# A change to a kernel

A Trainium2 kernel in raw Bass. Each change is traced through the code before it is run; then its result is given, and at the end why.

## The inputs

From the reference program:

~~~python
kernel_name = 'mk_metaformer_d2_conv_nhwc256_r4_540b03'
~~~

The reference program's inputs, by name, type and shape:

~~~text
x: float32 [8, 32, 32, 64]
L0_conv_gamma: float32 []
L0_ffn_gate_w: float32 [64, 16]
L0_ffn_gate_b: float32 [16]
L0_ffn_w1: float32 [16, 64, 128]
L0_ffn_w2: float32 [16, 64, 128]
L0_ffn_w3: float32 [16, 128, 64]
L1_conv_kernel: float32 [3, 3, 64, 64]
L1_ffn_W_gat: float32 [64, 16]
L1_ffn_att_src: float32 [4, 4]
L1_ffn_att_dst: float32 [4, 4]
L1_ffn_b_gat: float32 [16]
L1_ffn_ln_gamma: float32 [16]
L1_ffn_ln_beta: float32 [16]
L1_ffn_W1: float32 [4, 64, 128]
L1_ffn_b1: float32 [4, 128]
L1_ffn_W2: float32 [4, 128, 64]
L1_ffn_b2: float32 [4, 64]
L1_ffn_edge_index: int32 [2, 262144]
~~~

## The kernel

This version passes the check below. Parts that the changes do not touch are left out, as marked.

~~~python
import itertools
import math
from contextlib import ExitStack
import concourse.bass as bass
from concourse import mybir
F32 = mybir.dt.float32
BF16 = mybir.dt.bfloat16
I32 = mybir.dt.int32
U32 = mybir.dt.uint32
ALU = mybir.AluOpType
ACT = mybir.ActivationFunctionType
X = mybir.AxisListType.X
P = 128
B, HW_, C = 8, 1024, 64
# ... lines 15 to 26 left out
LAP = 3
ROW = 24
HEADS, NE = 4, 4
Q = HEADS * (NE + 1)
# ... lines 31 to 34 left out
        self.engine, self.sem, self.n = engine, sem, 0
# ... lines 36 to 53 left out
def wait_apart(engine, sem, value, spare):
    register, met, least = spare
    engine.reg_mov(register, value)
    engine.wait_ge(met, least)
    engine.wait_ge(sem, register)
# ... lines 59 to 237 left out
        nth = self.HALF_ROUNDS * (4 * stage + q) + r
# ... lines 239 to 247 left out
        nth = self.HALF_ROUNDS * (4 * stage + q) + r
# ... lines 249 to 290 left out
    def vector(self, dve, st, y, x, nth, y_ready, meanwhile=None):
# ... lines 292 to 301 left out
        self.engine, self.sem, self.i, self.per, self.n = engine, sem, i, per, 0
# ... lines 303 to 333 left out
def two_weights(dve, st, a, name, out, tops, masks, gap, gap_exp, gap_ready, exp_ready, nth=0):
    G, K = out.shape[1], out.shape[2]
# ... lines 336 to 359 left out
        self.G, self.K = G, K
# ... lines 361 to 371 left out
        G, K = self.G, self.K
# ... lines 373 to 387 left out
        self.K, self.H = w1.shape[0], w1.shape[2]
# ... lines 389 to 420 left out
    K, H, ws, u3 = weights.K, weights.H, weights.ws, weights.u3
# ... lines 422 to 464 left out
        before = a.sb("before", [P, K])
# ... lines 466 to 929 left out
GROUPS = 4
GB = T // GROUPS
GC = GB * HEADS
# ... lines 933 to 1058 left out
        self.K, self.H = W1.shape[0], W1.shape[2]
# ... lines 1060 to 1078 left out
    S = 32
# ... lines 1080 to 1320 left out
BATCHES = 3
STRAY_STEPS = 31
def graph(nc, last_weights, att_src, att_dst, b1, W2, b2, stacks, eo, ident, upper, keys_dram, table, starts, ad_sb, sums,
          tops, times, b_gat, ln_gamma, ln_beta, x_sb, out_dram):
    REST = starts.REST
    K, H, wgs, us = last_weights.K, last_weights.H, last_weights.wgs, last_weights.us
# ... lines 1327 to 1330 left out
    with ExitStack() as ctx:
# ... lines 1332 to 1364 left out
        SEQ = LAP * GROUPS
# ... lines 1366 to 1384 left out
        stray_term = a.sb("stray_term", [P, Q])
# ... lines 1386 to 1390 left out
        blocks = [work[:, n * half_words:(n + 1) * half_words].bitcast(BF16).rearrange("p (t n) -> p t n", n=P)
                  for n in range(GROUPS + 2)]
        hot_last, hot = blocks[0:BATCHES], blocks[2:]
        last_i = h_sb.rearrange("p t k -> p (t k)").bitcast(I32)
        stride, span = 4 * K * C, BATCHES * GB
        eo_pairs = eo[:, :, :].rearrange("p t k -> p (t k)").bitcast(BF16).rearrange("p (w two) -> p w two", two=2)
        last_n16, last_b16 = (eo_pairs.rearrange("p (g w) two -> p g w two", w=stride)[:, :, n * span:(n + 1) * span, :]
                              for n in range(2))
        spent = [v[:, :].bitcast(F32) for v in stacks]
        weighted = spent[0][:, 0:TB * K * C].rearrange("p (t e c) -> p t e c", t=TB, e=K)
        added2 = spent[0][:, TB * K * C:TB * K * C + TB * 2 * C].rearrange("p (t e c) -> p t e c", t=TB, e=2)
        vec = a.sb("vec", [P, 3, F])
        last_row = a.sb("last_row", [P, ROW])
        absent = a.sb("absent", [P, T])
        used = 0
        def take(*shape):
            nonlocal used
            words = math.prod(shape)
            used += words
            v = spent[1][:, used - words:used]
            if len(shape) == 1:
                return v
            names = "abc"[:len(shape)]
            return v.rearrange(f"p ({' '.join(names)}) -> p {' '.join(names)}", **dict(zip(names, shape)))
        shared, top = take(TP, HEADS), take(TP, HEADS)
        gaps, exps = take(2, TP, HEADS), take(2, TP, HEADS)
        part3, total, inverse = take(TP, Q), take(TP, Q), take(TP, HEADS)
        agg, scores, gate = take(TP, F), take(TP, NE), take(TP, NE)
        order, chosen, others = take(NE), take(TP, NE), take(TP, NE)
        best, gap2, gap2_exp = take(TP), take(TP), take(TP)
        masks, firsts = [take(TP, NE) for _ in range(2)], [take(TP) for _ in range(2)]
        shares = [take(TP) for _ in range(2)]
        norm = Norm(a, "norm", TP, F, 1e-5, take(TP, F))
        carved = 0
        def carve(words):
            nonlocal carved
            carved += words
            return work[:, carved - words:carved]
        stray_hot_n, stray_hot_b, stray_hotT = carve(P), carve(T), carve(2 * P)
        same, later_same, apart = carve(P), carve(P), carve(P)
        choice = carve(2 * T * HEADS).rearrange("p (n t h) -> p n t h", n=2, h=HEADS)
        score_wide = carve(HEADS * P).rearrange("p (h e) -> p h e", h=HEADS)
        joined = carve(HEADS * P).rearrange("p (h e) -> p h e", h=HEADS)
        found_wide = carve(T * (HEADS + 1)).rearrange("p (t h) -> p t h", t=T)
        term_wide = carve(T * Q).rearrange("p (t q) -> p t q", t=T)
        new_tops, kept_tops, stray_fall, stray_decay = (
            carve(T * HEADS).rearrange("p (t h) -> p t h", t=T) for _ in range(4))
        hotT = [a.sb(f"hotT{n}", [P, GB * P], BF16) for n in range(2)]
        hot_block = [hotT[n // 2][:, n % 2 * GB * T:(n % 2 + 1) * GB * T].rearrange("p (t b) -> p t b", b=T)
                     for n in range(BATCHES)]
        raw = a.sb("raw", [P, GB, HEADS])
        score = a.sb("score", [P, GB, HEADS])
        fresh = [a.sb(f"fresh{n}", [GC, 2, P]) for n in range(2)]
        high = a.sb("high", [GC, P])
        ends = a.sb("ends", [GC, P])
        left = a.sb("left", [P, GC])
        end_parts = a.sb("end_parts", [P, 3, GC], BF16)
        none = a.sb("none", [P, GB])
        found = a.sb("found", [P, GB, HEADS])
        now = a.sb("now", [P, GC])
        fall = a.sb("fall", [P, GC])
        decay = a.sb("decay", [P, GB, HEADS])
        left2 = a.sb("left2", [P, GC])
        now_parts = a.sb("now_parts", [P, 3, GC], BF16)
        gap = a.sb("gap", [P, GC])
        weight = a.sb("weight", [P, GB, HEADS])
        term = last_weights.left[:, 0:GB * Q]
        term_parts = a.sb("term_parts", [P, 3, GB * Q], BF16)
        feats = a.ps("feats", [P, 2, 512])
        h1 = a.ps("h1", [H, 2, G])
        acc = a.ps("acc", [P, 2, G])
        back = a.ps("back", [P, 4, K * C])
        node_ps, keys_ps = feats[:, 0, :], feats[:, 1, :]
        hot_ps = [h1[:, n, :] for n in range(2)]
        side, chain = acc[:, 0, :], acc[:, 1, :]
        back_flat = back[:, :, :].rearrange("p q c -> p (q c)")
        spread_ps = back_flat[0:GC, 0:2 * K * C]
        times_ps = keys_ps[:, 384:384 + T]
        stray_ps, pick_ps, wide_ps = h1[:, 0, :], h1[:, 1, :], acc[:, 0, :]
        stray_sum_ps = acc[:, 1, :], back_flat[:, 0:2 * K * C], back_flat[:, 2 * K * C:4 * K * C]
# ... lines 1471 to 1477 stand in the diff
        stored = a.sem("rows_stored")
        h1_ready = a.sem("h1_ready")
        h1_read = a.sem("h1_read")
        hidden_read = a.sem("hidden_read")
        acc_read = a.sem("acc_read")
        back_ready = a.sem("back_ready")
        added = a.sem("added")
        marks = {}
        numbered = a.sem("numbered")
        first = a.sem("first_steps")
        first_lap_steps = a.sem("first_lap_steps")
        final_steps = a.sem("final_lap_steps")
        steps = a.sem("steps")
        at_ready = a.sem("at_ready")
        keys_in = a.sem("keys_in")
        keys_turned = a.sem("keys_turned")
        src_ready = a.sem("src_ready")
        rows_in = [[a.sem(f"rows_in{n}_{g}") for g in range(GROUPS)] for n in range(LAP)]
        rows_read = a.sem("rows_read")
        flags_ready = a.sem("flags_ready")
        hot_ready = a.sem("hot_ready")
        hot_turned = a.sem("hot_turned")
        hot_copied = a.sem("hot_copied")
        side_ready = a.sem("side_ready")
        last_made = a.sem("last_made")
        last_ready = a.sem("last_ready")
        score_ready = a.sem("score_ready")
        flags_spread = a.sem("flags_spread")
        fresh_ready = a.sem("fresh_ready")
        score_turned = a.sem("score_turned")
        ends_ready = a.sem("ends_ready")
        ends_turned = a.sem("ends_turned")
        end_parts_ready = a.sem("end_parts_ready")
        found_ready = a.sem("found_ready")
        fall_ready = a.sem("fall_ready")
        decay_ready = a.sem("decay_ready")
        now_parts_ready = a.sem("now_parts_ready")
        now_ready = a.sem("now_ready")
        gap_ready = a.sem("gap_ready")
        weight_ready = a.sem("weight_ready")
        term_parts_ready = a.sem("term_parts_ready")
        sum_ready = a.sem("sum_ready")
        closed = a.sem("times_closed")
        vec_in = a.sem("vec_in")
        last_in = a.sem("last_in")
        route_steps = a.sem("route_steps")
        gaps_ready = a.sem("gaps_ready")
        exps_ready = a.sem("exps_ready")
        normed = a.sem("normed")
        gap2_ready = a.sem("gap2_ready")
        gap2_exp_ready = a.sem("gap2_exp_ready")
        result = a.sem("result_ready")
        sent = a.sem("result_stored")
        gaps_marks = {}
        times_read = a.sem("times_read")
        last_counted = a.sem("last_counted")
        late_at_ready = a.sem("late_at_ready")
        late_in = a.sem("late_in")
        late_steps = a.sem("late_steps")
        few_steps = a.sem("few_steps")
        stray_src_ready = a.sem("stray_src_ready")
        stray_in = a.sem("stray_in")
        stray_steps = a.sem("stray_steps")
        stray_hot_ready = a.sem("stray_hot_ready")
        stray_turned = a.sem("stray_turned")
        stray_copied = a.sem("stray_copied")
        stray_spread = a.sem("stray_spread")
        stray_score_ready = a.sem("stray_score_ready")
        stray_score_turned = a.sem("stray_score_turned")
        stray_gap_ready = a.sem("stray_gap_ready")
        stray_weight_ready = a.sem("stray_weight_ready")
        found_wide_ready = a.sem("found_wide_ready")
        stray_found = a.sem("stray_found")
        term_wide_ready = a.sem("term_wide_ready")
        stray_summed = a.sem("stray_summed")
        stray_fall_ready = a.sem("stray_fall_ready")
        stray_decay_ready = a.sem("stray_decay_ready")
        block = ctx.enter_context(nc.Block())
        key_elements = keys_dram.rearrange("(n a) -> n a", a=1)
        LAST = GROUPS - 1
# ... lines 1558 to 1570 left out
        def _(pool):
# ... lines 1572 to 1588 left out
            def gather_group(lap, u, g):
                if g == 0:
                    wait_apart(pool, src_ready, lap * LAP + (u + 1), spare)
                wait_apart(pool, rows_read, lap * SEQ + (u * GROUPS + g + 1), spare)
                for t in range(g * GB, (g + 1) * GB):
                    gather(pool, rows[:, u, t, :], table, src[u][:, t:t + 1].bitcast(U32), rows_in[u][g])
            for s in range(SEQ):
                gather_group(0, *turn_major(s))
            with pool.Fori(1, last_lap) as lap:
                for s in range(SEQ):
                    u, g = turn_major(s)
                    gather_group(lap, u, g)
                    if u == 1 and g == LAST:
                        wait_apart(pool, at_ready, lap + 2, spare)
                        gather(pool, krow[:, :], key_elements, at_i[0:T, :], keys_in)
            for s in range(SEQ):
# ... lines 1605 to 1612 left out
        def _(dve):
# ... lines 1614 to 1645 left out
            nd.link(dve.tensor_copy(own_rows[:, :, 0:Q].rearrange("p t (h k) -> p t h k", k=NE + 1)[:, :, :, 1:NE + 1],
                                    h_sb[:, :, :].rearrange("p t (h k) -> p t h k", k=NE)))
            nd.link(dve.tensor_copy(own_rows[:, :, Q:ROW], as_sb[:, :, :]))
# ... lines 1649 to 1677 left out
            def one_hot(s, u, g):
                equal_to(hot[s % 4], node_ps, P, local16[:, u, tiles(g), :]).then_inc(hot_ready, 1)
# ... lines 1680 to 1689 left out
            nd.mark(dve.tensor_copy(sums[:, :, :], own_rows[:, :, 0:Q]))
# ... lines 1691 to 1758 left out
            with dve.Fori(0, strays) as c:
# ... lines 1760 to 1772 left out
                sy.link(dve.tensor_tensor(stray_raw[:, :], stray_rows[:, Q:ROW], picked[:, 0, :], ALU.add))
# ... lines 1774 to 1793 left out
                sy.link(dve.tensor_tensor(stray_term[:, :].rearrange("p (h k) -> p h k", h=HEADS),
                                          stray_rows[:, 0:Q].rearrange("p (h k) -> p h k", h=HEADS),
                                          per_channel(stray_weight[:, :], NE + 1), ALU.mult))
                dve.tensor_tensor(term_wide, per_channel(stray_hot_b, Q),
                                  stray_term[:, :].unsqueeze(1).to_broadcast([P, T, Q]), ALU.mult).then_inc(term_wide_ready, 1)
# ... lines 1799 to 1811 left out
                for n, bank in enumerate(stray_sum_ps):
                    piece = slice(n * 512, min((n + 1) * 512, T * Q))
# ... lines 1814 to 1829 left out
                return v.rearrange("p t (h k) -> p t h k", h=HEADS)
            def wide(v, n):
                return v.unsqueeze(3).to_broadcast([P, TP, HEADS, n])
            def vector(m):
                return vec[:, m, :].unsqueeze(1).to_broadcast([P, TP, F])
            def route_gaps(q):
                if q == 0:
                    dve.wait_ge(last_in, 16)
                    dve.wait_ge(vec_in, 48)
                    for k in range(NE):
                        rt.mark(dve.memset(order[:, k:k + 1], float(NE - k)))
                now = tiles(q)
                rt.link(dve.tensor_tensor(shared, last_row[:, Q:ROW].unsqueeze(1).to_broadcast([P, TP, HEADS]), ad_sb[:, now, :], ALU.add))
                rt.link(dve.scalar_tensor_tensor(shared, shared, 0.2, shared, ALU.mult, ALU.max))
                rt.link(dve.tensor_tensor(shared, shared, per_channel(absent[:, now], HEADS), ALU.add))
                rt.link(dve.tensor_tensor(top, tops[:, now, :], shared, ALU.max))
                rt.mark(dve.tensor_tensor(gaps[:, 0, :, :], tops[:, now, :], top, ALU.subtract))
                gaps_marks[q] = rt.n
                dve.tensor_tensor(gaps[:, 1, :, :], shared, top, ALU.subtract).then_inc(gaps_ready, 1)
            def route_totals(q):
                now = tiles(q)
                dve.wait_ge(exps_ready, q + 1)
                rt.mark(dve.tensor_tensor(by_head(total), by_head(sums[:, now, :]), wide(exps[:, 0, :, :], NE + 1), ALU.mult))
                rt.link(dve.tensor_tensor(exps[:, 1, :, :], exps[:, 1, :, :], per_channel(times[:, now], HEADS), ALU.mult))
                rt.link(dve.tensor_tensor(by_head(part3), by_head(last_row[:, 0:Q].unsqueeze(1).to_broadcast([P, TP, Q])),
                                          wide(exps[:, 1, :, :], NE + 1), ALU.mult))
                rt.link(dve.tensor_tensor(total, total, part3, ALU.add))
                rt.link(dve.tensor_scalar(inverse, by_head(total)[:, :, :, 0], 1e-16, None, ALU.add))
                rt.link(dve.reciprocal(inverse, inverse))
                rt.link(dve.tensor_tensor(by_head(agg), by_head(total)[:, :, :, 1:NE + 1], wide(inverse, NE), ALU.mult))
                rt.link(dve.tensor_tensor(agg, agg, vector(0), ALU.add))
                norm.center(dve, rt, agg, agg)
            def route_scores(q):
                norm.scale(dve, rt, agg, q, normed)
                dve.wait_ge(normed, q + 1)
                rt.link(dve.tensor_tensor(agg, agg, vector(1), ALU.mult))
                rt.link(dve.tensor_tensor(agg, agg, vector(2), ALU.add))
                rt.link(dve.tensor_reduce(scores, agg.rearrange("p t (h k) -> p t k h", h=HEADS), X, ALU.add))
                rt.link(dve.tensor_scalar(scores, scores, 1.0 / HEADS, None, ALU.mult))
                rank = order.unsqueeze(1).to_broadcast([P, TP, NE])
                for n, values in enumerate((scores, others)):
                    rt.link(dve.tensor_reduce(firsts[n], values, X, ALU.max))
                    rt.link(dve.tensor_tensor(chosen, values, per_channel(firsts[n], NE), ALU.is_equal))
                    rt.link(dve.tensor_tensor(chosen, chosen, rank, ALU.mult))
                    rt.link(dve.tensor_reduce(best, chosen, X, ALU.max))
                    rt.link(dve.tensor_tensor(masks[n], rank, per_channel(best, NE), ALU.is_equal))
                    if n == 0:
                        rt.link(dve.scalar_tensor_tensor(others, masks[0], FAR, scores, ALU.mult, ALU.add))
                dve.tensor_tensor(gap2, firsts[1], firsts[0], ALU.subtract).then_inc(gap2_ready, 1)
            def route_image(q, half=0):
                if half == 0:
                    dve.wait_ge(gap2_exp_ready, q + 1)
                    rt.link(dve.tensor_scalar(shares[1], gap2_exp, 1.0, None, ALU.add))
                    rt.link(dve.reciprocal(shares[0], shares[1]))
                    rt.link(dve.tensor_tensor(shares[1], shares[0], gap2_exp, ALU.mult))
                    rt.mark(dve.tensor_tensor(masks[0], masks[0], per_channel(shares[0], NE), ALU.mult))
                    rt.link(dve.tensor_tensor(masks[1], masks[1], per_channel(shares[1], NE), ALU.mult))
                    rt.link(dve.tensor_tensor(gate, masks[0], masks[1], ALU.add))
                b = 2 * q + half
                now = slice(b * TB, (b + 1) * TB)
                rt.link(dve.tensor_tensor(weighted, eo[:, now, :].rearrange("p t (e c) -> p t e c", e=K),
                                          gate[:, half * TB:(half + 1) * TB, :].unsqueeze(3).to_broadcast([P, TB, K, C]), ALU.mult))
                rt.link(dve.tensor_tensor(added2, weighted[:, :, 0:2, :], weighted[:, :, 2:4, :], ALU.add))
                rt.link(dve.tensor_tensor(x_sb[:, now, :], x_sb[:, now, :], added2[:, :, 0, :], ALU.add))
                dve.tensor_tensor(x_sb[:, now, :], x_sb[:, now, :], added2[:, :, 1, :], ALU.add).then_inc(result, 1)
                dve.wait_ge(result, b + 1)
            def join_lap(lap, st, order_of, first=False, final=False):
                def at(s):
                    return lap * SEQ + (s + 1)
                def add_sums(s):
                    dve.wait_ge(sum_ready, at(s))
                    now_sums = sums[:, tiles(order_of(s)[1]), :]
                    st.link(dve.tensor_tensor(now_sums, now_sums, sum_ps.rearrange("p (t q) -> p t q", q=Q), ALU.add))
                for s in range(SEQ):
                        u, g = order_of(s)
                        done = s // LAP - 1
                        mine = rows[:, u, tiles(g), :]
                        dve.wait_ge(side_ready, at(s))
                        dve.wait_ge(rows_in[u][g], lap * (16 * GB) + 16 * GB)
                        st.link(dve.tensor_tensor(raw[:, :, :], mine[:, :, Q:ROW],
# ... lines 1910 to 1917 stand in the diff
                            if s == GROUPS + LAST - 1:
                                dve.wait_ge(keys_turned, lap + 2)
                                place_sources(st, 0)
                                place_sources(st, 1)
                            if s == 2 * GROUPS:
                                for n in range(GROUPS):
                                    dve.wait_ge(rows_in[2][n], lap * (16 * GB) + 16 * GB)
                                place_sources(st, 2)
                        if first and s == SEQ - 1:
                            place_sources(st, 2)
                        if s == SEQ - 1 and not final:
                            dve.wait_ge(flags_ready, lap + 1)
                            keep_fields(st)
                            place_fields(st)
                        dve.wait_ge(fresh_ready, at(s))
                        dve.wait_ge(score_turned, at(s))
                        st.link(dve.tensor_tensor_scan(high[:, :], fresh[s % 2][:, 0, :], score_ps, 0.0, ALU.add, ALU.max))
                        dve.tensor_tensor(ends[:, :], high[:, :], fresh[s % 2][:, 1, :], ALU.mult).then_inc(ends_ready, 1)
                        if s == SEQ - 1 and not final:
                            place_flags(st)
                            step_keys(st)
                        dve.wait_ge(ends_turned, at(s))
                        split(dve, st, end_parts, end_ps, left[:, :], end_parts_ready)
                        if not final or s < SEQ - 1:
                            one_hot(s + 1, *order_of((s + 1) % SEQ))
                        st.link(dve.tensor_scalar(none[:, :], seen_ps, 0.5, FAR, ALU.is_lt, ALU.mult))
                        dve.wait_ge(found_ready, at(s))
                        st.link(dve.tensor_tensor(found[:, :, :], found_ps.rearrange("p (t h) -> p t h", h=HEADS),
                                                  per_channel(none[:, :], HEADS), ALU.add))
                        old = tops[:, tiles(g), :].rearrange("p t h -> p (t h)")
                        st.link(dve.tensor_tensor(now[:, :], found[:, :, :].rearrange("p t h -> p (t h)"), old, ALU.max))
                        dve.tensor_tensor(fall[:, :], old, now[:, :], ALU.subtract).then_inc(fall_ready, 1)
# ... lines 1950 to 1955 stand in the diff
                        st.link(dve.scalar_tensor_tensor(gap[:, :], now_ps, -1.0, score[:, :, :].rearrange("p t h -> p (t h)"),
                                                         ALU.mult, ALU.add))
                        dve.tensor_scalar(gap[:, :], gap[:, :], 0.0, None, ALU.min).then_inc(gap_ready, 1)
                        dve.wait_ge(decay_ready, at(s))
                        by_head = sums[:, tiles(g), :].rearrange("p t (h k) -> p t h k", h=HEADS)
                        st.mark(dve.tensor_tensor(by_head, by_head,
                                                  decay[:, :, :].unsqueeze(3).to_broadcast([P, GB, HEADS, NE + 1]), ALU.mult))
                        dve.wait_ge(weight_ready, at(s))
                        st.link(dve.tensor_tensor(term[:, :].rearrange("p (t h k) -> p t h k", t=GB, h=HEADS),
                                                  mine[:, :, 0:Q].rearrange("p t (h k) -> p t h k", h=HEADS),
                                                  weight[:, :, :].unsqueeze(3).to_broadcast([P, GB, HEADS, NE + 1]), ALU.mult))
                        dve.sem_inc(rows_read, 1)
                        split(dve, st, term_parts, term[:, :], term[:, :], term_parts_ready)
                        if final and s >= LAP and s % LAP == LAP - 1:
                            route_image(done, 1)
                        if s == SEQ - 1:
                            add_sums(s)
            join_lap(0, Steps(dve, first_lap_steps), turn_major, first=True)
            with dve.Fori(1, last_lap) as lap:
                st = LoopSteps(dve, steps, lap - 1, LAP_STEPS)
                join_lap(lap, st, turn_major)
                st.end()
            join_lap(last_lap, Steps(dve, final_steps), group_major, final=True)
            route_gaps(GROUPS - 1)
            route_totals(GROUPS - 1)
            route_scores(GROUPS - 1)
            route_image(GROUPS - 1)
            route_image(GROUPS - 1, 1)
        @block.tensor
        def _(pe):
            for t in range(T):
                for n in range(3):
                    ins = pe.matmul(feats[:, t // 32, (t % 32) * F:(t % 32 + 1) * F],
                                    stacks[n // 2][:, t * P:(t + 1) * P], wgs[n][:, :], start=(n == 0), stop=(n == 2))
            ins.then_inc(feats_ready, 1)
            last_lap = pe.value_load(starts.turns_i[0:1, 0:1], min_val=2, max_val=EC)
            late_trips = pe.value_load(starts.turns_i[0:1, 2:3], min_val=1, max_val=ES)
            strays = pe.value_load(starts.turns_i[0:1, 3:4], min_val=1, max_val=SC)
            few_trips = pe.value_load(starts.turns_i[0:1, 4:5], min_val=1, max_val=starts.FEW * 8 // GB)
            pe.wait_ge(loaded, 80)
            spare = pe.alloc_register(f"pe_spare_{a.phase}"), loaded, 80
            def turn_keys(nth):
                wait_apart(pe, keys_in, nth * 16 + 16, spare)
                for u in range(LAP):
                    ins = pe.transpose(keys_ps[:, u * T:(u + 1) * T], krow[:, u * P:(u + 1) * P], ident[0:T, 0:T])
                ins.then_inc(keys_turned, 1)
            def out_product(n, e):
                wait_apart(pe, h1_read, n + 3, spare)
                half = (e % 2) * C
                pe.matmul(acc[half:half + C, e // 2, :], u2[:, e, :], hidden[:, e, :], start=True, stop=True)\
                    .then_inc(hidden_read, 1)
            def turn_back(g):
                wait_apart(pe, acc_read, g + 2, spare)
                pe.wait_ge(added, g + 1)
                for q in range(4):
                    for pair in range(2):
                        ins = pe.transpose(back[:, q, pair * P:(pair + 1) * P], folded[:, pair, q * P:(q + 1) * P],
                                           ident[:, :])
                ins.then_inc(back_ready, 1)
            def group(g, first):
                tokens = [s[:, bass.ds(g * G, G)] for s in stacks]
                for e in range(K):
                    n = g * K + e
                    wait_apart(pe, h1_read, n + 1, spare)
                    for m in range(3):
                        if m == 1 and e == LAG:
                            wait_apart(pe, acc_read, g + 1, spare)
                        ins = pe.matmul(h1[:, e % 2, :], us[m][:, e * H:(e + 1) * H], tokens[m // 2],
                                        start=(m == 0), stop=(m == 2))
                    ins.then_inc(h1_ready, 1)
                    if e >= LAG or not first:
                        out_product(n - LAG, (e - LAG) % K)
                    if e < BATCHES:
                        count_lasts(g * BATCHES + e, e)
                    if e == K - 1 and not first:
                        turn_back(g - 1)
            def count_lasts(nth, at):
                wait_apart(pe, last_ready, nth + 1, spare)
                for t in range(GB):
                    ins = pe.matmul(times_ps, hot_last[at][:, t, :], hot_block[at][:, t, :], start=False, stop=False)
                ins.then_inc(last_counted, 1)
            pe.wait_ge(node_steps, marks["feats"])
            turn_keys(0)
            pe.wait_ge(at_ready, 2)
            pe.matmul(times_ps, zero16[:, :], zero16[:, 0:T], start=True, stop=False)
            group(0, True)
            with pe.Fori(1, FFN_GROUPS) as g:
                group(g, False)
            for e in range(K - LAG, K):
                out_product((FFN_GROUPS - 1) * K + e, e)
            turn_back(FFN_GROUPS - 1)
            with pe.Fori(0, late_trips) as r:
                count_lasts(r + FFN_GROUPS * BATCHES, 0)
            with pe.Fori(0, few_trips) as r:
                count_lasts(late_trips + r + FFN_GROUPS * BATCHES, 1)
            pe.matmul(times_ps, zero16[:, :], zero16[:, 0:T], start=False, stop=True).then_inc(closed, 1)
            pe.wait_ge(times_read, 1)
            turn_keys(1)
            pe.wait_ge(added, FFN_GROUPS + 1)
            with pe.Fori(0, strays) as c:
                wait_apart(pe, stray_hot_ready, c + 1, spare)
                pe.transpose(stray_ps[:, 0:P], stray_hot_n, ident[:, :])
                pe.transpose(stray_ps[0:T, P:2 * P], stray_hot_b, ident[:, :]).then_inc(stray_turned, 1)
                wait_apart(pe, stray_copied, c * 2 + 2, spare)
                pe.matmul(stray_ps[:, 2 * P:3 * P], stray_hotT[:, 0:P], stray_hotT[:, 0:P], start=True, stop=True)
                pe.matmul(stray_ps[:, 3 * P:4 * P], stray_hotT[0:T, P:2 * P], stray_hotT[0:T, P:2 * P], start=True, stop=True)
                for n, values in enumerate((ad_sb, tops)):
                    ins = pe.matmul(pick_ps[:, n * T * HEADS:(n + 1) * T * HEADS], stray_hotT[:, 0:P],
                                    values[:, :, :].rearrange("p t h -> p (t h)"), start=True, stop=True)
                ins.then_inc(stray_spread, 1)
                wait_apart(pe, stray_score_ready, c + 1, spare)
                for h in range(HEADS):
                    ins = pe.transpose(wide_ps[:, h * P:(h + 1) * P], score_wide[:, h, :], ident[:, :])
                ins.then_inc(stray_score_turned, 1)
                wait_apart(pe, found_wide_ready, c + 1, spare)
                pe.matmul(stray_ps[:, 0:T * (HEADS + 1)], stray_hot_n, found_wide.rearrange("p t h -> p (t h)"), start=True, stop=True)\
                    .then_inc(stray_found, 1)
                wait_apart(pe, term_wide_ready, c + 1, spare)
                flat_terms = term_wide.rearrange("p t q -> p (t q)")
                for n, bank in enumerate(stray_sum_ps):
                    piece = slice(n * 512, min((n + 1) * 512, T * Q))
                    ins = pe.matmul(bank[:, 0:piece.stop - piece.start], stray_hot_n, flat_terms[:, piece], start=True, stop=True)
                ins.then_inc(stray_summed, 1)
            def turn_hot(nth, s, halves=(0, 1)):
                wait_apart(pe, hot_ready, nth + 1, spare)
                for half in halves:
                    for t in range(GB // 2):
                        ins = pe.transpose(hot_ps[half][:, :].bitcast(BF16)[:, t * P:(t + 1) * P],
                                           hot[s % 4][:, half * (GB // 2) + t, :], ident16[:, :])
                    ins.then_inc(hot_turned, 1)
            def spread_ad(nth, s, g):
                wait_apart(pe, hot_copied, nth * 2 + 2, spare)
                for t in range(GB):
                    for n in range(3):
                        ins = pe.matmul(ad_ps[:, t * HEADS:(t + 1) * HEADS], hotT[s % 2][:, t * P:(t + 1) * P],
                                        ad_parts[:, n, g * GB + t, :], start=(n == 0), stop=(n == 2))
                for t in range(GB):
                    ins = pe.matmul(seen_ps[:, t:t + 1], hot[s % 4][:, t, :], one16[:, :], start=True, stop=True)
                ins.then_inc(side_ready, 1)
            def spread_flags(u, g):
                for n, factor in enumerate((spread_far, spread)):
                    ins = pe.matmul(spread_ps[:, n * P:(n + 1) * P], factor[:, tiles(g), :].rearrange("p t h -> p (t h)"),
                                    flags[:, u, n:n + P], start=True, stop=True)
                ins.then_inc(flags_spread, 1)
            turn_hot(0, 0)
# ... lines 2101 to 2106 stand in the diff
                    next_u, next_g = order_of((s + 1) % SEQ)
                    if s == GROUPS + 1 and not first and not final:
                        turn_keys(lap + 1)
                    wait_apart(pe, score_ready, nth + 1, spare)
# ... lines 2111 to 2116 stand in the diff
                            ins = pe.matmul(found_ps[:, t * HEADS:(t + 1) * HEADS], hot[s % 4][:, t, :],
                                            end_parts[:, n, t * HEADS:(t + 1) * HEADS], start=(n == 0), stop=(n == 2))
                    ins.then_inc(found_ready, 1)
                    if more:
                        turn_hot(nth + 1, s + 1, (0,))
                    wait_apart(pe, now_parts_ready, nth + 1, spare)
                    for t in range(GB):
                        for n in range(3):
                            ins = pe.matmul(now_ps[:, t * HEADS:(t + 1) * HEADS], hotT[s % 2][:, t * P:(t + 1) * P],
                                            now_parts[:, n, t * HEADS:(t + 1) * HEADS], start=(n == 0), stop=(n == 2))
                    ins.then_inc(now_ready, 1)
                    if more:
                        turn_hot(nth + 1, s + 1, (1,))
                        spread_ad(nth + 1, s + 1, next_g)
# ... lines 2131 to 2142 stand in the diff
            join_lap(last_lap, group_major, final=True)
        @block.scalar
        def _(act):
            act.wait_ge(loaded, 80)
            def copy_sums(g):
                act.wait_ge(back_ready, g + 1)
                act.wait_ge(hidden_read, g * K + K + 4)
                act.activation(folded[:, :, :], acc[:, :, :], ACT.Copy).then_inc(acc_read, 1)
            def group(g, first):
                for e in range(K):
                    n = g * K + e
                    act.wait_ge(h1_ready, n + 1)
                    act.wait_ge(hidden_read, n + 1)
                    act.activation(hidden[:, e, :], h1[:, e % 2, :], ACT.Gelu, bias=ub1[:, e:e + 1]).then_inc(h1_read, 1)
                    if e == LAG - 1 and not first:
                        copy_sums(g - 1)
            group(0, True)
            with act.Fori(1, FFN_GROUPS) as g:
                group(g, False)
            copy_sums(FFN_GROUPS - 1)
            turns = act.value_load(starts.turns_i[0:1, 1:2], min_val=2 * LAP, max_val=EC + LAP)
            strays = act.value_load(starts.turns_i[0:1, 3:4], min_val=1, max_val=SC)
            with act.Fori(0, strays) as c:
                act.wait_ge(stray_turned, c + 1)
                act.activation(stray_hotT[:, 0:P], stray_ps[:, 0:P], ACT.Copy).then_inc(stray_copied, 1)
                act.activation(stray_hotT[0:T, P:2 * P], stray_ps[0:T, P:2 * P], ACT.Copy).then_inc(stray_copied, 1)
                act.wait_ge(stray_gap_ready, c + 1)
                act.activation(stray_weight[:, :], stray_gap[:, :], ACT.Exp).then_inc(stray_weight_ready, 1)
                act.wait_ge(stray_fall_ready, c + 1)
                act.activation(stray_decay.rearrange("p t h -> p (t h)"), stray_fall.rearrange("p t h -> p (t h)"), ACT.Exp)\
                    .then_inc(stray_decay_ready, 1)
            def copy_hot(nth, g):
                for half in range(2):
                    act.wait_ge(hot_turned, nth * 2 + (half + 1))
                    width = GB * P // 2
                    act.activation(hotT[g % 2][:, half * width:(half + 1) * width], hot_ps[half][:, :].bitcast(BF16), ACT.Copy)\
                        .then_inc(hot_copied, 1)
            def copy_flags(nth, g):
                act.wait_ge(flags_spread, nth + 1)
                act.activation(fresh[g % 2][:, :, :].rearrange("p n e -> p (n e)"), spread_ps[:, 0:2 * P], ACT.Copy)\
                    .then_inc(fresh_ready, 1)
            copy_hot(0, 0)
            copy_flags(0, 0)
            def exp_group(nth, s, more=True):
                if more:
                    copy_hot(nth + 1, s + 1)
                act.wait_ge(fall_ready, nth + 1)
                act.activation(decay[:, :, :].rearrange("p t h -> p (t h)"), fall[:, :], ACT.Exp).then_inc(decay_ready, 1)
                act.wait_ge(gap_ready, nth + 1)
                act.activation(weight[:, :, :].rearrange("p t h -> p (t h)"), gap[:, :], ACT.Exp).then_inc(weight_ready, 1)
                if more:
                    copy_flags(nth + 1, s + 1)
            def route_exps(q):
                act.wait_ge(gaps_ready, q + 1)
                act.wait_ge(route_steps, gaps_marks[q])
                act.activation(exps, gaps, ACT.Exp).then_inc(exps_ready, 1)
            def route_gate(q):
                act.wait_ge(gap2_ready, q + 1)
                act.activation(gap2_exp, gap2, ACT.Exp).then_inc(gap2_exp_ready, 1)
            with act.Fori(0, turns) as k:
                for g in range(GROUPS):
                    exp_group(k * GROUPS + g, g)
            for s in range(SEQ):
                done = s // LAP - 1
                if done >= 0:
                    if s % LAP == 0:
                        route_exps(done)
                    elif s % LAP == 1:
                        norm.scalar(act, done)
                    else:
                        route_gate(done)
                exp_group(turns * GROUPS + s, s, s < SEQ - 1)
            route_exps(GROUPS - 1)
            norm.scalar(act, GROUPS - 1)
            route_gate(GROUPS - 1)
        @block.sync
        def _(sp):
            for n, v in enumerate((att_src, att_dst)):
                sp.dma_start(att[:, n, :], v.rearrange("h k -> (h k)").partition_broadcast(P)).then_inc(loaded, 16)
            with nc.allow_non_contiguous_dma(reason="small bias"):
# ... lines 2223 to 2236 left out
def build(nc, x, gamma, gate_w, gate_b, w1, w2, w3, kernel_w, W_gat, att_src, att_dst, b_gat, ln_gamma, ln_beta,
# ... lines 2238 to 2243 left out
    with ExitStack() as ctx:
# ... lines 2245 to 2249 left out
        sums = a.sb("sums", [P, T, Q])
# ... lines 2251 to 2293 left out
~~~

## The check

Each version is built for the chip and then run in the instruction-level simulator with its race detector on. The run must end, and the outputs must be finite and agree with the reference within bounds. A version can fail by a data race, a semaphore race, a deadlock, NaN or inf, wrong values, a read of memory that it has not written, or a refusal by the build. The simulator fills memory that was never written with NaN and refuses most reads of bytes that still belong to an earlier tile.

## Change 1, to the kernel above

~~~diff
--- before.py
+++ after.py
@@ -1471,7 +1471,7 @@
         ad_ps, seen_ps = side[:, 0:GC], side[:, GC:GC + GB]
         score_ps = side[0:GC, P:2 * P]
         end_ps, found_ps, now_ps = (chain[:, n * GC:(n + 1) * GC] for n in range(3))
-        sum_ps = chain[:, 3 * GC:3 * GC + GB * Q]
+        sum_ps = back_flat[:, 2 * K * C:2 * K * C + GB * Q]
         loaded = a.sem("weights_in")
         feats_ready = a.sem("feats_ready")
         node_steps = a.sem("node_steps")
@@ -1910,8 +1910,6 @@
                                                   ad_ps.rearrange("p (t h) -> p t h", h=HEADS), ALU.add))
                         dve.scalar_tensor_tensor(score[:, :, :], raw[:, :, :], 0.2, raw[:, :, :], ALU.mult, ALU.max)\
                             .then_inc(score_ready, 1)
-                        if s > 0:
-                            add_sums(s - 1)
                         if final and s >= LAP and s % LAP == 0:
                             route_gaps(done)
                         if not first and not final:
@@ -1950,6 +1948,8 @@
                         split(dve, st, now_parts, now[:, :], left2[:, :], now_parts_ready)
                         dve.wait_ge(fall_ready, at(s))
                         st.mark(dve.tensor_copy(old, now[:, :]))
+                        if s > 0:
+                            add_sums(s - 1)
                         if final and s >= LAP:
                             (route_totals, route_scores, route_image)[s % LAP](done)
                         dve.wait_ge(now_ready, at(s))
@@ -2101,6 +2101,13 @@
             spread_ad(0, 0, 0)
             wait_apart(pe, flags_ready, 1, spare)
             spread_flags(0, 0)
+            def sum_terms(nth, s):
+                wait_apart(pe, term_parts_ready, nth + 1, spare)
+                for t in range(GB):
+                    for n in range(3):
+                        ins = pe.matmul(sum_ps[:, t * Q:(t + 1) * Q], hot[s % 4][:, t, :],
+                                        term_parts[:, n, t * Q:(t + 1) * Q], start=(n == 0), stop=(n == 2))
+                ins.then_inc(sum_ready, 1)
             def join_lap(lap, order_of, first=False, final=False):
                 for s in range(SEQ):
                     nth, more = lap * SEQ + s, not final or s < SEQ - 1
@@ -2111,6 +2118,8 @@
                     pe.transpose(score_ps, score[:, :, :].rearrange("p t h -> p (t h)"), ident[:, :]).then_inc(score_turned, 1)
                     wait_apart(pe, ends_ready, nth + 1, spare)
                     pe.transpose(end_ps, ends[:, :], ident[0:GC, 0:GC]).then_inc(ends_turned, 1)
+                    if s > 0:
+                        sum_terms(lap * SEQ + (s - 1), s - 1)
                     wait_apart(pe, end_parts_ready, nth + 1, spare)
                     for t in range(GB):
                         for n in range(3):
@@ -2131,12 +2140,8 @@
                         if s == SEQ - 1:
                             wait_apart(pe, flags_ready, lap + 2, spare)
                         spread_flags(next_u, next_g)
-                    wait_apart(pe, term_parts_ready, nth + 1, spare)
-                    for t in range(GB):
-                        for n in range(3):
-                            ins = pe.matmul(sum_ps[:, t * Q:(t + 1) * Q], hot[s % 4][:, t, :],
-                                            term_parts[:, n, t * Q:(t + 1) * Q], start=(n == 0), stop=(n == 2))
-                    ins.then_inc(sum_ready, 1)
+                    if s == SEQ - 1:
+                        sum_terms(nth, s)
             join_lap(0, turn_major, first=True)
             with pe.Fori(1, last_lap) as lap:
                 join_lap(lap, turn_major)
~~~

### Trace

1. The hunks in order.
 - Hunk 1 moves `sum_ps` from `chain` (bank `acc[:, 1]`) to `back_flat[:, 2*K*C : 2*K*C+GB*Q]`.
 - Hunk 2 drops `add_sums(s - 1)` from just after `score` on the Vector queue.
 - Hunk 3 puts it after `tensor_copy(old, now)`, ahead of the route calls.
 - Hunk 4 adds `sum_terms(nth, s)` on the PE queue (`term_parts_ready`, `hot[s % 4]`, `term_parts`, `sum_ps`, `sum_ready`).
 - Hunk 5 calls `sum_terms` for s-1 after the `end_ps` transpose.
 - Hunk 6 removes the sum block at the step's tail, keeping it only for s = SEQ-1.

2. Shapes. T = 8*1024/128 = 64, GB = 16, GC = 64, Q = 20, GB*Q = 320. With K = 4 and C = 64, `back` is 4*256 fp32 = 4 KiB per partition, two banks. `spread_ps` is columns 0 to 511, the first bank. The new `sum_ps` is columns 512 to 831, bytes 2048 to 3327, wholly inside the second. The stray pieces of 512, 512 and 256 agree with this bank split. `back_flat`, `K` and `C` exist before the new line. Each matmul writes 20 columns in one bank, and DVE reads a single PSUM input. Operands are legal.

3. Who else uses the second bank of `back`? In the printed lines, `turn_back` transposes and the third stray piece, `back_flat[:, 2*K*C:4*K*C]`, both before the join. Could the first sum matmul meet a stray read by DVE? `sum_terms(0, 0)` waits `term_parts_ready` >= 1, raised by DVE in join step 0, after the stray loop on the same in-order queue. The lines of the stray read's own links are left out, but DVE links throughout the join's step 0 stand between. ACT's read of `back` in the join is `copy_flags` on `spread_ps`, the other bank. Nothing shares the new bank during the join except PE writes and `add_sums`.

4. Accumulation bits. The Trainium skill's PSUM page says a `first_mm` clears the bits over the whole bank in the written quadrants. In `sum_terms` each t runs n = 0, 1, 2 to its end before the next t starts, and no other group is open in that bank. The earlier columns keep their data. Values stay right.

5. Semaphore values, lap 0. At s = 0 there is no call at the middle and none at the tail, since 0 is not SEQ-1. At s = 1, `sum_terms(0, 0)` waits `term_parts_ready` >= 1 and raises `sum_ready` to 1; DVE's `add_sums(0)` waits at(0) = 1. At s = 6, nth is 5, the wait is 6, and DVE waits at(5) = 6. At s = 11, the middle call gives nth 10, `sum_ready` 11; the tail call gives nth 11, `sum_ready` 12; DVE waits 11 and then 12. Lap 1, s = 1 gives nth 12, wait 13, and DVE waits 12+1 = 13. Twelve increments and twelve waits per lap, one each in order, so no wait can be met by a different increment. The step count of `st` per lap also stays at 12 adds, so `LAP_STEPS` need not change.

6. Is there a cycle? PE at step s waits `score_ready`(s), `ends_ready`(s), then `term_parts_ready` for s-1, `end_parts_ready`(s), `now_parts_ready`(s). DVE raises `term_parts_ready` for s-1 at the end of step s-1, before `score_ready`(s), so that wait is already met by program order. DVE at `add_sums(s - 1)` needs the sum matmuls, which stand before the found matmuls on PE; DVE has already passed `found_ready`(s). No cycle. At the tail of s = 11, PE waits `flags_ready` lap+2 and then `term_parts_ready`; DVE does `place_flags` before its `ends_turned` wait, so it comes first.

7. `turn_keys(lap + 1)` at s = 5 now precedes `sum_terms` for s = 4. Does its `keys_in` depend on DVE getting beyond step 5 of this lap? In lap 1 the wait is 48. Pool issues that gather at u = 1, g = 3, after `rows_read` 12+8 = 20 and `at_ready` 3. Pool's opening lap demands `rows_read` 1 to 12, the first of them before step 0 can have its rows, so twelve are likely raised ahead of the join in lines left out, and 20 then belongs to lap 0's eighth step. The third `at_ready` corresponds to lap 0's `step_keys`; its body is left out. Neither hangs on step 4's sum. Its PSUM target is `feats` bank 1, which printed DVE lines use at steps 6, 8 and 11, away from here.

8. PSUM write after read on `sum_ps`. `sum_terms` for s may write only after DVE has read s-1. It waits `term_parts_ready`(s). On DVE, `add_sums(s - 1)` is a `st.link`, followed within step s by further linked work (`gap`, `term`) and the split that raises it. At s = 11 the tail write likewise follows `add_sums(10)`. Next lap's `sum_terms(12, 0)` waits for step 0's terms, after `add_sums(11)`. Safe; the exact body of `link` is left out.

9. `term_parts` overwritten early? DVE's split in step s writes it after `add_sums(s - 1)` waited for `sum_ready` of s-1, the completion of the last matmul reading it. The Tensor engine page states that matmuls end in program order, so that one increment covers all 48.

10. `hot` slots live longer now. `sum_terms` for s-1 reads `hot[(s-1) % 4]` during step s. That slot is next written by `one_hot(s + 3)`, in DVE step s+2, two steps after DVE observed the sum in step s. For s-1 = 3, slot 0 is rewritten by `one_hot(8)` at step 4+... step 7, while the sum was seen in step 4. Correction to the general count: `one_hot(x)` runs in step x-1, so the rewrite of s-1 is x = s+3 at step s+2; for s-1 = 3, x = 7, slot 3, step 6, and the sum is seen in step 4. Wrap: 12 % 4 = 0 keeps slots aligned.

11. Bank collisions on the other banks. After `ends_turned`, DVE reads `end_ps` in `chain` while PE now runs sum matmuls: different banks. While PE writes `now_ps` in `chain`, DVE's `add_sums` reads `back`: different again. PE's `end_ps` transpose needs DVE finished with `now_ps` of s-1, read by a linked instruction before `ends_ready`. PE writing `spread_ps` beside a DVE read of `sum_ps` also touches separate banks. The removed tail wait guarded next-step writes; the first one to `side` waits `score_ready`(s+1), later than the removed wait's event, and to `chain` waits `ends_ready`.

12. Order of the arithmetic on `sums`. `add_sums(s - 1)` precedes the decay product of step s. In group-major order, g stays 0 for s = 0 to 2, so the add for s-1 lands before rescaling to the new top: correct recurrence. `route_totals(0)` at s = 3 comes after `add_sums(2)`. `route_gaps` now runs without that add but reads `tops`, `ad_sb`, `absent`, `last_row`, not `sums`. The last group's totals follow `add_sums(11)`.

13. Weighing. No count, bank, slot or ordering was found broken. The riskiest access is the delayed matmul into `sum_ps` from `term_parts` and `hot`; it is closed by `dve.wait_ge(sum_ready, at(s))` in `add_sums`, ahead of the next split. The remaining doubt is in the left-out step helpers. The forecast is a pass.

Verdict before the run: it passes the check (chance of passing: 90 in 100).

### Result

The version passed the check.

## Why change 1 passed

A near version failed with a data race:

~~~text
PsumBankConflict: PSUM bank conflict (core 0): DVE READ(edges_acc) and the earlier PE WRITE(edges_acc) both use PSUM bank 5, partitions 0-31, and nothing orders them: the earlier instruction is PE instruction #5091 and engine DVE is only synchronized with PE instructions through #5070.
Prior Instruction I-22046 :  PE Matmult out=[dt.float32@edges_acc_set+824:[[1024, 128], [1, 20]]] in=[dt.bfloat16@edges_term_parts_set+760:[[960, 128], [1, 20]], dt.bfloat16@edges_work_set+4864:[[12288, 128], [1, 128]]] start_tensor_calc=False stop_tensor_calc=True tile_size=(128, 128) tile_position=(0, 0) 
[cut]
~~~

From that version to this one:

~~~diff
--- before.py
+++ after.py
@@ -1472,5 +1472,5 @@
         score_ps = side[0:GC, P:2 * P]
         end_ps, found_ps, now_ps = (chain[:, n * GC:(n + 1) * GC] for n in range(3))
-        sum_ps = chain[:, 3 * GC:3 * GC + GB * Q]
+        sum_ps = back_flat[:, 2 * K * C:2 * K * C + GB * Q]
         loaded = a.sem("weights_in")
         feats_ready = a.sem("feats_ready")
~~~

The risky place is the interval after `pe.transpose(end_ps, ends[:, :], ident[0:GC, 0:GC]).then_inc(ends_turned, 1)`. PE goes straight on to `sum_terms` for s-1, while DVE, released by `dve.wait_ge(ends_turned, at(s))`, reads `end_ps` in `split`. `end_ps` lies in `chain`, so the sums must not. The line that keeps it right is `sum_ps = back_flat[:, 2 * K * C:2 * K * C + GB * Q]`: columns 512 to 831, all in the second bank of `back`.

The near version kept `sum_ps` in `chain`. Its message fits exactly: +824 in `edges_acc` is 512 + 192 + 120, the tile t = 6 of `sum_ps`. With stop set that is n = 2, the 21st sum matmul, and #5091 - 21 = #5070, so #5070 fits the `end_ps` transpose. The DVE read is therefore likely `split` reading `end_ps`.

The deciding rule is from the PSUM page and the message: two engines on the same bank and quadrant collide even at disjoint columns, so they must be ordered. The kernel before the change was protected by order: the sums waited for `term_parts_ready`, which DVE raises after its `now_ps` read, and `add_sums` ran before the next `ends_ready`.

On a chip. No chip run of this version is shown, and a pass in the simulator leaves that open.

The trace in hindsight. The forecast was right. Step 11 decided it: `end_ps` in `chain` against sum matmuls in another bank is exactly the pair the near version broke. Step 13 ranked `term_parts` and `hot` as riskiest instead, though the run shows the bank to be the danger.

Step 10 has false words: "slot 0 is rewritten by one_hot(8) at step 4+... step 7". For s-1 = 3 the slot is 3, rewritten by `one_hot(7)` in step 6; the same step corrects this. Steps 7 and 8 leaned on left-out bodies (`step_keys`, `link`), and step 12 on the unprinted `group_major`. The pass settles those doubts for the simulated run only.

To carry over. When PE work is moved to just after a matmul or transpose whose increment releases another engine, check that its PSUM output is in a different bank or quadrant from the one that engine then reads, not merely in different columns, unless a wait orders it after that read.
